# A change to a kernel

A Trainium2 kernel in raw Bass. Each change is traced through the code before it is run; then its result is given, and at the end why.

## The inputs

From the reference program:

~~~python
kernel_name = 'mk_decoder_postln_d1_seqx_r8_1c3205'
~~~

The reference program's inputs, by name, type and shape:

~~~text
x: float32 [4, 256, 256]
ctx_512: float32 [4, 256, 64]
L0_attn_W_qkv: float32 [256, 768]
L0_attn_W_out: float32 [256, 256]
L0_attn_b_out: float32 [256]
L0_xattn_Wq: float32 [64, 64]
L0_xattn_Wk: float32 [64, 64]
L0_xattn_gamma_raw: float32 []
L0_ffn_gate_w: float32 [8, 256]
L0_ffn_w_gate: float32 [8, 128, 256]
L0_ffn_w_up: float32 [8, 128, 256]
L0_ffn_w_down: float32 [8, 256, 128]
L0_ffn_sh_gate: float32 [256, 256]
L0_ffn_sh_up: float32 [256, 256]
L0_ffn_sh_down: float32 [256, 256]
L0_ffn_se_gate_w: float32 [1, 256]
~~~

## The kernel

This version passes the check below. Parts that the changes do not touch are left out, as marked.

~~~python
from contextlib import ExitStack
import concourse.bass as bass
from concourse import mybir
F32 = mybir.dt.float32
BF16 = mybir.dt.bfloat16
I32 = mybir.dt.int32
U32 = mybir.dt.uint32
ALU = mybir.AluOpType
ACT = mybir.ActivationFunctionType
AX = mybir.AxisListType
P = 128
FP8_MAX = 448.0
# ... lines 13 to 19 left out
def decoder_layer(nc, x, ctx_512, W_qkv, W_out, b_out, Wq, Wk, gamma_raw, gate_w, w_gate, w_up, w_down,
                  sh_gate, sh_up, sh_down, se_gate_w, out):
    B, S, C = x.shape
    TOK = B * S
    NT = TOK // P
    QT = S // P
    KC = C // P
    NH = 16
    HD = C // NH
    HG = P // HD
# ... lines 30 to 32 left out
    TOPK = max(1, int(S * TOP_K_RATIO))
    ROUNDS = (TOPK + 7) // 8
# ... lines 35 to 37 left out
    NF = NE + NS
    NW = NE + 1
    SLOT = 32
    NG = NH // 4
    ER = 8
    NSF = KC * QT * HG // 2
    assert HM == P and QT == 2 and KC == 2 and D == 64
    es = ExitStack()
    with es:
# ... lines 47 to 67 left out
        headmask = sb("headmask", [P, HG])
        sel = sb("sel", [P, NH, P], BF16)
        iota = sb("iota", [P, NE])
        warm = sb("warm", [P, 4 * P], BF16)
# ... lines 72 to 76 left out
        sim = sb("sim", [P, NT, S])
# ... lines 78 to 82 left out
        gam = sb("gam", [P, 5])
        qkraw = sb("qkraw", [P, 2, KC, TOK])
        vraw = sb("vraw", [P, NT, C])
# ... lines 86 to 95 left out
        k8 = sb("k8", [P, KC, S], BF16)
        q8 = sb("q8", [P, 2, KC, S], BF16)
        kmask = sb("kmask", [P, 2, NH, S], BF16)
        v8 = sb("v8", [P, 2, QT, NH, SLOT])
        negm = sb("negm", [P, QT, NH])
# ... lines 101 to 104 left out
        rsum = sb("rsum", [P, QT, NH])
        attn = place_qkv[:, NG * S:NG * S + QT * C].rearrange("p (t c) -> p t c", t=QT)
        aT = sb("aT", [P, KC, S])
        pre1 = sb("pre1", [P, QT, C])
# ... lines 109 to 138 left out
        bank = {n: es.enter_context(nc.psum_tensor(n, [P, 512], F32))
                for n in ("SA0", "SA1", "ST0", "ST1", "AV0", "AV1", "MG", "MU")}
# ... lines 141 to 143 left out
        def plan(key, name):
            place[key] = (name, count[name])
            count[name] += 1
        four = ("AV0", "AV1", "MG", "MU")
        NWT = 3 * KC * NF // 4
        NWG = 2 * KC * NF // 4
        plan(("cw",), "SA0")
        plan(("ct", 0), "SA1")
        plan(("cq", 0, 0), "SA0")
        plan(("cq", 1, 0), "ST0")
        plan(("sim", 0), "SA1")
        plan(("sim", 1), "SA0")
# ... lines 156 to 163 stand in the diff
            plan(key, four[n % 4])
        for n in range(4):
            plan(("mx", n), "ST1")
        for b in range(B):
            for h in range(NH):
                plan(("st", b, h), ("ST0", "ST1")[h % 2])
            plan(("av", b, 0), "AV0")
            plan(("av", b, 1), "AV0")
        for b in range(2):
            for i in range(NSF):
                plan(("s", b, i), ("SA0", "SA1")[i % 2])
            plan(("mT", b), "SA0")
        for b in range(B):
            if 1 < b + 1 < B:
                plan(("mT", b + 1), "SA0")
            plan(("at", b), "SA0")
            plan(("avt", b, 1), "SA1")
            if b + 2 < B:
                for i in range(NSF):
                    plan(("s", b + 2, i), ("SA0", "SA1")[i % 2])
        for b in range(B):
            for name in ("avt", "aT", "op", "x2t", "rt", "cT"):
                plan((name, b, 0) if name == "avt" else (name, b), "AV1")
        plan(("gw",), "MG")
        for n in range(NWG, NWT):
            plan(("wt", n), ("MU", "MG")[n % 2])
        for b in range(B):
            for f in range(NF // 2):
                plan(("g", b, f), "MG")
                plan(("u", b, f), "MU")
            for t in range(QT):
                plan(("y", b, t), (("MG", "MU") if b + 1 < B else ("SA0", "SA1"))[t])
# ... lines 196 to 205 left out
        def full(eng, key):
            name, n = place[key]
            eng.wait_ge(filled[name], n + 1)
            return bank[name]
# ... lines 210 to 219 left out
        bias_added = sem("bias_added")
        gate_exp = sem("gamma_exp")
        tanh_done, topk_step, adj_done = sem("tanh_done"), sem("topk_step"), sem("adj_done")
# ... lines 223 to 226 left out
        quantized = [sem(f"quantized_{n}") for n in "qkv"]
        km_done = [sem(f"kmask{g}_done") for g in range(KC)]
        sums_done = sem("rounder_sums_done")
        warm_set = sem("warm_set")
# ... lines 231 to 239 left out
        yo_done, out_done = sem("yo_done"), [sem(f"out_done{i}") for i in range(2)]
        dve_step = sem("dve_step")
        NP2 = NF // 2
        block = es.enter_context(nc.Block())
        @block.sync
        def _(sp):
# ... lines 246 to 268 left out
            for b in range(B + 1):
                if b < B:
# ... lines 271 to 273 left out
                    if b >= 1:
                        sp.wait_ge(hid_done, NP2 * b)
                    sp.dma_start(cb[:, :, :], comb_dram[b:b + 1].broadcast_to((P, NW, S))).then_inc(cb_done, 16)
                if b >= 1:
                    for t in range(QT):
                        sp.wait_ge(yo_done, QT * (b - 1) + t + 1)
# ... lines 280 to 284 left out
        def _(pool):
# ... lines 286 to 292 left out
            pool.memset(headmask[:], 1.0).then_inc(const_step, 1)
# ... lines 294 to 297 left out
            pool.affine_select(out=headmask[:], in_=headmask[:], compare_op=ALU.is_ge, fill=0.0, base=0,
                               pattern=[[-HD, HG]], channel_multiplier=1).then_inc(const_step, 1)
            pool.affine_select(out=sel[:], in_=sel[:], compare_op=ALU.not_equal, fill=1.0, base=0,
                               pattern=[[-1, NH], [0, P]], channel_multiplier=1).then_inc(const_step, 1)
            pool.wait_ge(const_step, 6)
            pool.affine_select(out=headmask[:], in_=headmask[:], compare_op=ALU.is_ge, fill=0.0, base=HD - 1,
                               pattern=[[HD, HG]], channel_multiplier=-1).then_inc(consts, 1)
            pool.affine_select(out=sel[:], in_=sel[:], compare_op=ALU.not_equal, fill=1.0, base=-NH,
                               pattern=[[-1, NH], [0, P]], channel_multiplier=1).then_inc(consts, 1)
# ... lines 307 to 313 left out
            def on_grid(b, kind):
# ... lines 315 to 318 left out
                if kind == 2:
                    if b >= 2:
                        full(pool, ("av", b - 2, 1))
                    dst, form = v8[:, b % 2, :, :, 0:HD], dict(t=QT, h=NH)
                    a, c = (m[:, 2, :].rearrange("p (t h d) -> p t h d", **form) for m in (qs, qm))
                else:
                    if kind == 0 and b >= 2:
                        full(pool, ("st", b - 2, NH - 1))
                    if kind == 1:
                        for g in range(KC):
                            pool.wait_ge(km_done[g], HG * b)
                    dst = q8[:, b % 2] if kind == 0 else k8[:, :, :]
                    a, c = (m[:, kind, :].rearrange("p (k s) -> p k s", k=KC) for m in (qs, qm))
                pool.tensor_tensor(dst, a, c, ALU.subtract).then_inc(quantized[kind], 1)
            def inv_std(i, n, first=0, last=QT):
                pool.wait_ge(ve_s[i], n)
                pool.tensor_tensor(rstd[:, i, first:last], vare[:, i, first:last], halfneg[:, first:last], ALU.pow).then_inc(rstd_s[i], 1)
            def weigh_hidden(b, f):
# ... lines 337 to 343 left out
                n = b * NP2 + f
# ... lines 345 to 352 left out
            on_grid(0, 2)
            on_grid(1, 2)
            pool.wait_ge(ld_small, 32)
            for n in range(4):
                full(pool, ("xt", n))
            for t in range(NT):
                pool.tensor_tensor(x_sb[:, t, :], x_sb[:, t, :], bout[:], ALU.add).then_inc(bias_added, 1)
# ... lines 360 to 365 stand in the diff
                inv_std(1, b + 1)
# ... lines 367 to 374 stand in the diff
                inv_std(2, QT * (B - 1) + t + 1, t, t + 1)
        @block.scalar
        def _(act):
            def context_across(hf):
                src = full(act, ("ct", hf))
                release(act.copy(ctxT[0:D, hf * 512:(hf + 1) * 512], src[0:D, :]), ("ct", hf))
            def context_qk(hf):
# ... lines 382 to 384 left out
            def similarities(b):
                src = full(act, ("sim", b))
                release(act.mul(sim[:, QT * b:QT * (b + 1), :], src[:, :].rearrange("p (t s) -> p t s", t=QT), SIM_SCALE), ("sim", b))
# ... lines 388 to 394 left out
            def tanh_sim(b):
                read_out(act, ("sim", b))
                if b >= 1:
                    act.wait_ge(adj_done, QT * b)
                act.activation(sig[:, :, :], sim[:, QT * b:QT * (b + 1), :], ACT.Tanh, scale=0.5).then_inc(tanh_done, 1)
            def scale_qkv(b, kind):
                act.wait_ge(scales_done, 2 if kind < 2 else 3)
                if b >= 1:
                    act.wait_ge(quantized[kind], b)
                src = qkraw[:, kind, :, b * S:(b + 1) * S] if kind < 2 else vraw[:, QT * b:QT * (b + 1), :]
                act.activation(qs[:, kind, :].rearrange("p (t s) -> p t s", t=2), src, ACT.Copy,
                               scale=inv3[:, kind:kind + 1]).then_inc(scaled[kind], 1)
            def weights_out(n):
                src = full(act, ("wt", n))
                dst = (place_t[:, 0:KC * NF * P], place_t[:, KC * NF * P:2 * KC * NF * P],
                       wdT[:].rearrange("p f c -> p (f c)"))[n // (NWT // 3)]
                m = n % (NWT // 3)
                release(act.copy(dst[:, m * 512:(m + 1) * 512], src[:, :]), ("wt", n))
            def values_out(n):
                src = full(act, ("v", n))
                release(act.copy(vraw[:, 2 * n:2 * n + 2, :], src[:, :].rearrange("p (t c) -> p t c", t=2)), ("v", n))
            def spread_keys(b, g, first=0, last=HG):
                if first == 0:
                    act.wait_ge(consts, 9)
                    act.wait_ge(quantized[1], b + 1)
                    if b >= 2:
                        full(act, ("st", b - 2, NH - 1))
                for h in range(first, last):
                    act.activation(kmask[:, b % 2, g * HG + h, :], k8[:, g, :], ACT.Copy,
                                   scale=headmask[:, h:h + 1]).then_inc(km_done[g], 1)
            def exponentials(b, first, last):
                for h in range(first, last):
                    src = full(act, ("st", b, h))
                    grp = (b * NH + h) // 4 - ER // 4
                    if grp >= 0 and grp % 2 == 0:
                        act.wait_ge(av_half, grp // 2 + 1)
                    elif grp >= 0:
                        full(act, ("av", grp // NG, grp % NG // 2))
                    release(act.activation(expo[:, h % ER, :, :], src[:, :].rearrange("p (t s) -> p t s", t=QT), ACT.Exp,
                                           scale=cexp[:, 0:1]), ("st", b, h))
            def attended(b, i):
                src = full(act, ("av", b, i))
                if b >= 1 and i == 0:
                    full(act, ("avt", b - 1, QT - 1))
                release(act.copy(avT[:, 2 * i:2 * i + 2, :], src[:, :].rearrange("p (g s) -> p g s", g=2)), ("av", b, i))
            def silus(b, f):
                n = b * NP2 + f
                src = full(act, ("g", b, f))
                if n >= 2:
# ... lines 444 to 449 stand in the diff
            context_across(0)
            context_qk(0)
            x_across(0)
            similarities(0)
            qk_out(0)
            similarities(1)
            qk_out(1)
            x_across(2)
            act.wait_ge(ld_small, 32)
            act.activation(gam[:, 0:1], graw[:, :], ACT.Exp, scale=-1.0).then_inc(gate_exp, 1)
            for n in range(2, 8):
                qk_out(n)
# ... lines 462 to 490 stand in the diff
            for b in range(B):
                nxt, second = b + 1 < B, b + 2 < B
                if second:
                    scale_qkv(b + 2, 1)
                if nxt:
                    exponentials(b + 1, 0, 4)
                if second:
                    scale_qkv(b + 2, 0)
# ... lines 499 to 502 left out
                if b == 0:
                    src = full(act, ("gw",))
                    release(act.copy(gwT[:, :, :], src[:, 0:KC * 16].rearrange("p (k n) -> p k n", k=KC)[:, :, 0:NW]), ("gw",))
                    weights_out(NWG)
                    weights_out(NWG + 1)
                if nxt:
                    exponentials(b + 1, 4, 8)
                    tanh_sim(b + 1)
                if second:
                    scale_qkv(b + 2, 2)
                if b == 0:
                    weights_out(NWG + 2)
                if nxt:
                    exponentials(b + 1, 8, 12)
                    attended(b + 1, 0)
# ... lines 518 to 542 stand in the diff
        def _(dve):
            steps = [0]
            def step(ins):
                ins.then_inc(dve_step, 1)
                steps[0] += 1
                return steps[0]
            def after(n):
                dve.wait_ge(dve_step, n)
            dve.memset(warm[:], 0.0).then_inc(warm_set, 1)
            for e in range(NE):
                dve.memset(iota[:, e:e + 1], float(e))
            def topk_rounds(b, first, last):
# ... lines 555 to 560 stand in the diff
                            dve.wait_ge(topk_step, base + 4 * (r - 1) + 3 + t)
                        src = work[:, t, :] if r else sim[:, QT * b + t, :]
                        dve.max(top8[:, t, :], src).then_inc(topk_step, 1)
                    if r + 1 < ROUNDS:
                        for t in range(QT):
                            dve.wait_ge(topk_step, base + 4 * r + 1 + t)
                            src = work[:, t, :] if r else sim[:, QT * b + t, :]
                            dve.match_replace(work[:, t, :], top8[:, t, :], src, LOWEST).then_inc(topk_step, 1)
            def adjacency(b):
                dve.wait_ge(tanh_done, b + 1)
                after(gamma_step)
                n = step(dve.tensor_scalar(sig[:, :, :], sig[:, :, :], gam[:, 3:4], gam[:, 3:4], ALU.mult, ALU.add))
                dve.wait_ge(topk_step, (b + 1) * (4 * ROUNDS - 2))
                after(n)
                least = (TOPK - 1) % 8
                for t in range(QT):
                    dve.scalar_tensor_tensor(out=adj[:, t, :], in0=sim[:, QT * b + t, :], scalar=top8[:, t, least:least + 1],
                                             in1=sig[:, t, :], op0=ALU.is_ge, op1=ALU.mult).then_inc(adj_done, 1)
# ... lines 579 to 582 left out
            def gamma_factors():
                dve.wait_ge(gate_exp, 1)
                n = step(dve.tensor_scalar(gam[:, 1:2], gam[:, 0:1], 1.0, None, ALU.add))
                after(n)
                n = step(dve.reciprocal(gam[:, 2:3], gam[:, 1:2]))
                after(n)
                step(dve.tensor_scalar(gam[:, 3:4], gam[:, 2:3], 0.25, None, ALU.mult))
                return step(dve.tensor_scalar(gam[:, 4:5], gam[:, 2:3], -1.0, 2.0, ALU.mult, ALU.add))
            def x_across(n):
                src = full(dve, ("xt", n))
                release(dve.tensor_copy(xT[:, n % 2, (n // 2) * 512:(n // 2 + 1) * 512], src[:, :]), ("xt", n))
            def abs_max(kind, j, key, src):
                read_out(dve, key)
                return step(dve.tensor_reduce(amax[:, kind, j:j + 1], src, AX.X, ALU.max, apply_absolute_value=True))
            def rounders(b, kind):
                dve.wait_ge(scaled[kind], b + 1)
                n = step(dve.tensor_scalar(qm[:, kind, :].bitcast(I32), qs[:, kind, :].bitcast(I32), EXPONENT_BITS, None,
                                           ALU.bitwise_and))
# ... lines 601 to 618 stand in the diff
                    g, t, hp = i // (2 * HG // 2), (i // (HG // 2)) % 2, i % (HG // 2)
                    h = g * HG + 2 * hp
                    src = full(dve, ("s", b, i))
                    release(dve.tensor_reduce(negm[:, t, h:h + 2], src[:, :].rearrange("p (h s) -> p h s", h=2), AX.X,
                                              ALU.max, negate=True), ("s", b, i))
            def split_maxima(b):
                read_out(dve, ("s", b, NSF - 1))
                read_out(dve, ("s", b, NSF - 2))
                if b >= 1:
                    full(dve, ("mT", b - 1))
                dve.tensor_copy(mparts[:, :, 0:NH], negm[:, :, :]).then_inc(mparts_done, 1)
                dve.wait_ge(mparts_done, 2 * b + 1)
                dve.tensor_tensor(mparts[:, :, NH:2 * NH], negm[:, :, :], mparts[:, :, 0:NH], ALU.subtract).then_inc(mparts_done, 1)
            def maxima_across(b):
                src = full(dve, ("mT", b))
                if b >= 2:
                    full(dve, ("st", b - 2, NH - 1))
# ... lines 636 to 645 left out
            def heads_out(b):
                for t in range(QT):
                    src = full(dve, ("avt", b, t))[:, :].rearrange("p (h s) -> p h s", h=NH)
                    n = step(dve.reciprocal(rsum[:, t, :], src[:, :, HD]))
                    after(n)
                    n = step(dve.tensor_scalar(rsum[:, t, :], rsum[:, t, :], scale3[:, 2:3], None, ALU.mult))
                    after(n)
                    if b >= 1 and t == 0:
                        full(dve, ("aT", b - 1))
                    release(dve.tensor_tensor(attn[:, t, :].rearrange("p (h d) -> p h d", h=NH), src[:, :, 0:HD],
                                              rsum[:, t, :].unsqueeze(2).broadcast_to((P, NH, HD)), ALU.mult), ("avt", b, t))
# ... lines 657 to 662 stand in the diff
                statistics(0, pre1)
            def residual2(b):
                dve.wait_ge(rstd_s[0], b + 1)
                n = step(dve.tensor_scalar(rg[:, :], rstd[:, 0, :], gam[:, 4:5], None, ALU.mult))
                after(n)
                for t in range(QT):
                    n = step(dve.tensor_scalar(pre1[:, t, :], pre1[:, t, :], mv[:, 0, t, 0:1], rg[:, t:t + 1],
                                               ALU.subtract, ALU.mult))
# ... lines 671 to 680 left out
            def hidden(b, f):
                n = b * NP2 + f
                dve.wait_ge(emptied["MG"], place[("g", b, f)][1] + 1)
                if n >= 2:
                    dve.wait_ge(hid_done, n - 1)
                src = full(dve, ("u", b, f))
                release(dve.tensor_tensor(hid1[:, n % 2, :, :], src[:, :].rearrange("p (f s) -> p f s", f=2),
                                          silu[:, n % 2, :, :], ALU.mult), ("u", b, f))
            def experts_out(b, t):
                src = full(dve, ("y", b, t))
                release(dve.tensor_tensor(pre1[:, t, :], src[:, 0:C], x2[:, b % 2, t, :], ALU.add), ("y", b, t))
                read_out(dve, ("y", b, t))
                statistics(2, pre1, [t])
                dve.wait_ge(rstd_s[2], QT * b + t + 1)
                if b >= 2:
                    dve.wait_ge(out_done[b % 2], 16 * QT * (b // 2))
                dve.tensor_scalar(yo[:, b % 2, t, :], pre1[:, t, :], mv[:, 2, t, 0:1], rstd[:, 2, t:t + 1],
                                  ALU.subtract, ALU.mult).then_inc(yo_done, 1)
            def router_scores(b):
                src = full(dve, ("rt", b))[:, 0:QT * 16].rearrange("p (t n) -> p t n", t=QT)
                release(dve.tensor_copy(rsc[:, :, :], src[:, :, 0:NW]), ("rt", b))
                read_out(dve, ("rt", b))
                for t in range(QT):
                    n = step(dve.max(rtop[:, t, :], rsc[:, t, 0:NE]))
                dve.tensor_copy(rarg[:, :, 1], rsc[:, :, NE]).then_inc(rarg_done, 1)
                after(n)
                dve.tensor_tensor(rarg[:, :, 0], rtop[:, :, 0], rtop[:, :, 1], ALU.subtract).then_inc(rarg_done, 1)
                for t in range(QT):
                    n = step(dve.max_index(ridx[:, t, :], rtop[:, t, :], rsc[:, t, 0:NE]))
                after(n)
                return step(dve.tensor_copy(ridf[:, :, :], ridx[:, :, 0:2]))
            def router_weights(b, found):
# ... lines 713 to 715 left out
                after(found)
                after(n)
                for t in range(QT):
                    for j in range(2):
                        w = rw[:, t, 0:1] if j == 0 else rw2[:, t, 0:1]
                        n = step(dve.tensor_scalar(hot[:, t, j, :], iota[:, :], ridf[:, t, j:j + 1], w, ALU.is_equal, ALU.mult))
                after(n)
                if b >= 1:
                    full(dve, ("cT", b - 1))
# ... lines 725 to 738 stand in the diff
            src = full(dve, ("mx", 0))
            release(dve.tensor_reduce(gmax[:, :], src[0:2, 0:P], AX.X, ALU.max), ("mx", 0))
            read_out(dve, ("mx", 0))
            dve.tensor_scalar(gdiag[:, :], ident[0:2, 0:2], gmax[:, 0:1], None, ALU.mult).then_inc(gmax_done, 1)
            m = abs_max(2, 0, ("v", 0), vraw[:, 0:2, :].rearrange("p t c -> p (t c)"))
            src = full(dve, ("mx", 1))
            release(dve.tensor_scalar(scale3[:, 0:2], src[:, 0:2], 1.0 / FP8_MAX, None, ALU.mult), ("mx", 1))
            read_out(dve, ("mx", 1))
            dve.reciprocal(inv3[:, 0:2], scale3[:, 0:2]).then_inc(scales_done, 1)
# ... lines 748 to 793 stand in the diff
                    rounders(b + 2, 0)
                residual2(b)
# ... lines 796 to 832 stand in the diff
        def _(pe):
            def transposes(key, pieces):
                dst = begin_fill(pe, key)
                for put, src in pieces:
                    ins = pe.transpose(put(dst), src, ident[0:src.shape[0], 0:src.shape[0]])
                end_fill(ins, key)
            def context_across(hf):
                pe.wait_ge(ld_ctx[hf], 16)
                transposes(("ct", hf), [(lambda d, j=j: d[0:D, j * P:(j + 1) * P], ctx_sb[:, 4 * hf + j, :]) for j in range(4)])
# ... lines 842 to 846 left out
            def similarities(b):
                read_out(pe, ("cq", 1, b // 2))
                read_out(pe, ("cq", 0, b // 2))
                dst = begin_fill(pe, ("sim", b))
                for t in range(QT):
                    tok = (QT * b + t) * P
                    ins = pe.matmul(dst[:, t * S:(t + 1) * S], qkcT[:, 0, tok:tok + P], qkcT[:, 1, b * S:(b + 1) * S], start=True, stop=True)
                end_fill(ins, ("sim", b))
# ... lines 855 to 868 left out
            def values(n):
                if n == 0:
                    pe.wait_ge(ld_wv, 16)
                dst = begin_fill(pe, ("v", n))
                for i in range(2):
                    tok = (2 * n + i) * P
                    for k in range(KC):
                        ins = pe.matmul(dst[:, i * C:(i + 1) * C], xT[:, k, tok:tok + P], wqkv[:, k, 2 * C:3 * C],
                                        start=(k == 0), stop=(k == KC - 1))
                end_fill(ins, ("v", n))
# ... lines 879 to 890 left out
            def adjacency_transposes(b):
                pe.wait_ge(adj_done, QT * (b + 1))
                transposes(("at", b), [(lambda d, i=i, j=j: d[:, i * S + j * P:i * S + (j + 1) * P], adj[:, j, i * P:(i + 1) * P])
                                       for i in range(QT) for j in range(QT)])
            def query_scores(b, first, last):
                if first == 0:
                    pe.wait_ge(quantized[0], b + 1)
                for i in range(first, last):
                    g, t, hp = i // (2 * HG // 2), (i // (HG // 2)) % 2, i % (HG // 2)
                    if t == 0:
                        pe.wait_ge(km_done[g], HG * b + 2 * hp + 2)
                    h = g * HG + 2 * hp
                    dst = begin_fill(pe, ("s", b, i))
                    end_fill(pe.matmul(dst[:, :], q8[:, b % 2, g, t * P:(t + 1) * P], kmask[:, b % 2, h:h + 2, :],
                                       start=True, stop=True), ("s", b, i))
# ... lines 906 to 912 left out
            def key_scores(b, h):
                dst = begin_fill(pe, ("st", b, h))
                for t in range(QT):
                    pe.matmul(dst[:, t * S:(t + 1) * S], kmask[:, b % 2, h, t * P:(t + 1) * P], q8[:, b % 2, h // HG, :],
                              start=True, stop=False)
                    ins = pe.matmul(dst[:, t * S:(t + 1) * S], sel[:, h, :], mT[:, b % 2, :], start=False, stop=True)
                end_fill(ins, ("st", b, h))
            def attend(b, grp):
                key = ("av", b, grp // 2)
                dst = begin_fill(pe, key) if grp % 2 == 0 else bank[place[key][0]]
                if grp == 0:
                    pe.wait_ge(quantized[2], b + 1)
                for h in range(4 * grp + 2, 4 * grp + 4):
                    read_out(pe, ("st", b, h))
# ... lines 927 to 961 left out
            def experts_out(b, t, first, last):
                key = ("y", b, t)
                dst = begin_fill(pe, key) if first == 0 else bank[place[key][0]]
                if b == 0 and t == 0 and first == 0:
                    read_out(pe, ("wt", NWT - 1))
                    read_out(pe, ("wt", NWT - 2))
                for f in range(2 * first, 2 * last):
                    if t == 0 and f % 2 == 0:
                        pe.wait_ge(hid_done, NP2 * b + f // 2 + 1)
                    ins = pe.matmul(dst[:, 0:C], hid[:, f, t * P:(t + 1) * P], wdT[:, f, :],
                                    start=(f == 0), stop=(f == NF - 1))
                if last == NP2:
                    end_fill(ins, key)
            def tokens_across(b):
                pe.wait_ge(x2_done, QT * (b + 1))
                transposes(("x2t", b), [(lambda d, k=k, t=t: d[:, k * S + t * P:k * S + (t + 1) * P], x2[:, b % 2, t, k * P:(k + 1) * P])
                                        for k in range(KC) for t in range(QT)])
# ... lines 979 to 986 left out
            def route_across(b):
                pe.wait_ge(comb_done, 2 * (b + 1))
                transposes(("cT", b), [(lambda d, t=t: d[0:NW, t * P:(t + 1) * P], comb[:, t, :]) for t in range(QT)])
# ... lines 990 to 993 left out
            pe.wait_ge(warm_set, 1)
            for n in range(WARM):
                pe.matmul(bank["SA0"][:, :], warm[:, 0:P], warm[:, :], start=True, stop=True)
# ... lines 997 to 999 left out
            context_across(0)
# ... lines 1001 to 1004 left out
            similarities(0)
            queries_keys(0)
            similarities(1)
            queries_keys(1)
            x_across(2)
            x_across(3)
            for n in range(2, 8):
# ... lines 1012 to 1037 stand in the diff
            read_out(pe, ("mT", 0))
            for grp in range(NG):
                for j in range(4):
                    key_scores(0, 4 * grp + j)
                    query_scores(1, 4 * grp + j, 4 * grp + j + 1)
                if grp > 0:
                    attend(0, grp - 1)
            attend(0, NG - 1)
            maxima_across(1)
            for b in range(B):
                nxt, second, before = b + 1 < B, b + 2 < B, b > 0
                def scores_by_keys(grp):
                    if nxt:
                        for j in range(4):
                            key_scores(b + 1, 4 * grp + j)
                def filling(n):
                    if before:
                        experts_out(b - 1, n // 2, (0, 3)[n % 2], (3, NP2)[n % 2])
                    elif n == 0:
                        pe.wait_ge(ld_gw, 32)
                        transposes(("gw",), [(lambda d, k=k: d[:, k * 16:k * 16 + NW], gw_nat[:, k * P:(k + 1) * P]) for k in range(KC)])
                        weights_across(NWG)
                    else:
                        for m in range(NWG + n, NWT if n == 3 else NWG + n + 1):
                            weights_across(m)
                heads_across(b)
                if before and nxt:
                    maxima_across(b + 1)
                filling(0)
                if nxt:
# ... lines 1068 to 1070 left out
                filling(1)
                scores_by_keys(1)
                project(b)
                adjacency_transposes(b)
                if nxt:
                    attend(b + 1, 0)
                filling(2)
                scores_by_keys(2)
# ... lines 1079 to 1101 stand in the diff
            for f in range(NP2 - 2, NP2):
                for t in range(QT):
                    experts_out(B - 1, t, f, f + 1)
_INS = ['x', 'ctx_512', 'L0_attn_W_qkv', 'L0_attn_W_out', 'L0_attn_b_out', 'L0_xattn_Wq', 'L0_xattn_Wk',
        'L0_xattn_gamma_raw', 'L0_ffn_gate_w', 'L0_ffn_w_gate', 'L0_ffn_w_up', 'L0_ffn_w_down',
        'L0_ffn_sh_gate', 'L0_ffn_sh_up', 'L0_ffn_sh_down', 'L0_ffn_se_gate_w']
_OUTS = [((4, 256, 256), 'float32')]
def kernel(**inputs):
# ... lines 1110 to 1125 left out
~~~

## The check

Each version is built for the chip and then run in the instruction-level simulator with its race detector on. The run must end, and the outputs must be finite and agree with the reference within bounds. A version can fail by a data race, a semaphore race, a deadlock, NaN or inf, wrong values, a read of memory that it has not written, or a refusal by the build. The simulator fills memory that was never written with NaN and refuses most reads of bytes that still belong to an earlier tile.

## Change 1, to the kernel above

~~~diff
--- before.py
+++ after.py
@@ -156,8 +156,8 @@
         plan(("ct", 1), "SA1")
         plan(("cq", 0, 1), "SA0")
         plan(("cq", 1, 1), "ST0")
-        plan(("sim", 2), "SA1")
-        plan(("sim", 3), "SA0")
+        plan(("sim", 2), "ST0")
+        plan(("sim", 3), "ST0")
         early = [("xt", 0), ("xt", 1), ("qk", 0), ("qk", 1), ("xt", 2), ("xt", 3)]
         early += [("qk", n) for n in range(2, 8)] + [("v", n) for n in range(4)] + [("wt", n) for n in range(NWG)]
         for n, key in enumerate(early):
@@ -360,6 +360,8 @@
             for b in range(B):
                 if b + 2 < B:
                     on_grid(b + 2, 1)
+                if b > 0:
+                    inv_std(2, QT * (b - 1) + 1, 0, 1)
                 inv_std(0, b + 1)
                 if b + 2 < B:
                     on_grid(b + 2, 0)
@@ -367,8 +369,7 @@
                 if b + 2 < B:
                     on_grid(b + 2, 2)
                 if b > 0:
-                    for t in range(QT):
-                        inv_std(2, QT * (b - 1) + t + 1, t, t + 1)
+                    inv_std(2, QT * b, 1, QT)
                 for f in range(NP2):
                     weigh_hidden(b, f)
             for t in range(QT):
@@ -444,6 +445,8 @@
                     read_out(act, ("u", (n - 2) // NP2, (n - 2) % NP2))
                 release(act.activation(silu[:, n % 2, :, :], src[:, :].rearrange("p (f s) -> p f s", f=2),
                                        ACT.Silu), ("g", b, f))
+            act.wait_ge(warm_set, 1)
+            act.activation(gam[:, 1:2], warm[:, 0:1], ACT.Exp)
             act.wait_ge(consts, 2)
             src = full(act, ("cw",))
             release(act.copy(wcT[0:D, :, 0:D], src[0:D, 0:2 * D].rearrange("p (k d) -> p k d", k=2)), ("cw",))
@@ -462,29 +465,36 @@
                 if n == 4:
                     tanh_sim(0)
             values_out(0)
-            values_out(1)
+            context_across(1)
             scale_qkv(0, 1)
             scale_qkv(0, 0)
-            values_out(2)
-            values_out(3)
-            context_across(1)
+            for n in range(1, 4):
+                values_out(n)
             spread_keys(0, 1, 0, 4)
+            scale_qkv(1, 1)
             context_qk(1)
             spread_keys(0, 1, 4, HG)
-            scale_qkv(1, 1)
             similarities(2)
             similarities(3)
+            weights_out(0)
+            weights_out(1)
+            scale_qkv(0, 2)
             scale_qkv(1, 0)
-            scale_qkv(0, 2)
-            for n in range(NWG):
+            weights_out(2)
+            weights_out(3)
+            spread_keys(1, 0, 0, 4)
+            weights_out(4)
+            weights_out(5)
+            spread_keys(1, 0, 4, HG)
+            for n in range(6, NWG):
                 weights_out(n)
-                if n == 3:
-                    spread_keys(1, 0)
-            spread_keys(1, 1, 0, 4)
             scale_qkv(1, 2)
+            spread_keys(1, 1, 0, 2)
             exponentials(0, 0, 4)
-            spread_keys(1, 1, 4, HG)
-            exponentials(0, 4, 12)
+            spread_keys(1, 1, 2, 5)
+            exponentials(0, 4, 8)
+            spread_keys(1, 1, 5, HG)
+            exponentials(0, 8, 12)
             attended(0, 0)
             exponentials(0, 12, NH)
             attended(0, 1)
@@ -518,25 +528,27 @@
                 if b == 0:
                     weights_out(NWG + 3)
                     weights_out(NWG + 4)
-                if second:
-                    spread_keys(b + 2, 0)
-                if nxt:
-                    exponentials(b + 1, 12, NH)
+                if second and b > 0:
+                    spread_keys(b + 2, 0, 0, 4)
                 src = full(act, ("x2t", b))
                 release(act.copy(x2T[:, b % 2, :, :], src[:, :].rearrange("p (k s) -> p k s", k=KC)), ("x2t", b))
                 if nxt:
-                    attended(b + 1, 1)
-                if second:
-                    spread_keys(b + 2, 1, 0, 4)
-                silus(b, 0)
+                    exponentials(b + 1, 12, 14)
                 act.wait_ge(rarg_done, 2 * (b + 1))
                 act.activation(rtanh[:, :, :], rarg[:, :, :], ACT.Tanh, scale=0.5).then_inc(rtanh_done, 1)
-                if second:
-                    spread_keys(b + 2, 1, 4, HG)
+                if nxt:
+                    exponentials(b + 1, 14, NH)
+                if second and b > 0:
+                    spread_keys(b + 2, 0, 4, HG)
+                if nxt:
+                    attended(b + 1, 1)
                 src = full(act, ("cT", b))
                 if b >= 1:
                     act.wait_ge(comb_written, 16 * b)
                 release(act.copy(combT[:, :], src[0:NW, 0:S]), ("cT", b))
+                silus(b, 0)
+                if second:
+                    spread_keys(b + 2, 1)
                 for f in range(1, NP2):
                     silus(b, f)
         @block.vector
@@ -555,6 +567,8 @@
                 base = b * (4 * ROUNDS - 2)
                 if first == 0:
                     read_out(dve, ("sim", b))
+                    if b >= 1:
+                        dve.wait_ge(adj_done, QT * b)
                 for r in range(first, last):
                     for t in range(QT):
                         if r > 0:
@@ -601,18 +615,21 @@
                 after(n)
                 dve.tensor_scalar(qm[:, kind, :], qm[:, kind, :], E4M3_LEAST_NORMAL, E4M3_ROUNDER,
                                   ALU.max, ALU.mult).then_inc(rounders_done[kind], 1)
-            def quantize_keys():
+            def quantize_first():
                 rounders(0, 1)
+                rounders(0, 0)
                 dve.wait_ge(rounders_done[1], 1)
                 n = step(dve.tensor_tensor(qs[:, 1, :], qs[:, 1, :], qm[:, 1, :], ALU.add))
                 after(n)
                 dve.tensor_tensor(k8[:, :, :], qs[:, 1, :].rearrange("p (k s) -> p k s", k=KC),
                                   qm[:, 1, :].rearrange("p (k s) -> p k s", k=KC), ALU.subtract).then_inc(quantized[1], 1)
-            def spread_keys(first, last):
+            def spread_keys(b, first, last):
                 dve.wait_ge(consts, 9)
-                dve.wait_ge(quantized[1], 1)
+                dve.wait_ge(quantized[1], b + 1)
+                if b >= 2:
+                    full(dve, ("st", b - 2, NH - 1))
                 for h in range(first, last):
-                    dve.tensor_scalar(kmask[:, 0, h, :], k8[:, 0, :], headmask[:, h:h + 1], None,
+                    dve.tensor_scalar(kmask[:, b % 2, h, :], k8[:, 0, :], headmask[:, h:h + 1], None,
                                       ALU.mult).then_inc(km_done[0], 1)
             def row_maxima(b, first, last):
                 for i in range(first, last):
@@ -657,6 +674,8 @@
             def residual1(b):
                 src = full(dve, ("op", b))
                 dve.wait_ge(bias_added, NT)
+                if b >= 1:
+                    dve.wait_ge(yo_done, QT * (b - 1) + 1)
                 release(dve.tensor_tensor(pre1[:, :, :], src[:, :].rearrange("p (t c) -> p t c", t=QT),
                                           x_sb[:, QT * b:QT * (b + 1), :], ALU.add), ("op", b))
                 read_out(dve, ("op", b))
@@ -725,14 +744,14 @@
                 dve.tensor_copy(comb[:, :, NE], rw[:, :, 1]).then_inc(comb_done, 1)
                 dve.tensor_tensor(comb[:, :, 0:NE], hot[:, :, 0, :], hot[:, :, 1, :], ALU.add).then_inc(comb_done, 1)
             x_across(1)
-            topk_rounds(0, 0, 1)
+            topk_rounds(0, 0, 3)
             x_across(3)
             for n in range(8):
                 hf, kind, g = n // 4, (n // 2) % 2, n % 2
                 m = abs_max(kind, 2 * hf + g, ("qk", n), qkraw[:, kind, g, hf * 512:(hf + 1) * 512])
-                if n < 5:
-                    topk_rounds(0, n + 1, n + 2)
-                if n == 5:
+                if n < 3:
+                    topk_rounds(0, n + 3, n + 4)
+                if n == 4:
                     gamma_step = gamma_factors()
             after(m)
             dve.tensor_reduce(amax3[:, 0:2], amax[:, 0:2, :], AX.X, ALU.max).then_inc(amax_done, 1)
@@ -748,46 +767,50 @@
             n = step(dve.tensor_scalar(cexp[:, :], scale3[:, 0:1], HD ** -0.5, None, ALU.mult))
             after(n)
             dve.tensor_scalar(cexp[:, :], cexp[:, :], scale3[:, 1:2], None, ALU.mult).then_inc(scales_done, 1)
+            quantize_first()
+            spread_keys(0, 0, 4)
             m = abs_max(2, 1, ("v", 1), vraw[:, 2:4, :].rearrange("p t c -> p (t c)"))
-            quantize_keys()
-            rounders(0, 0)
-            spread_keys(0, 4)
-            for n in range(2, 4):
-                m = abs_max(2, n, ("v", n), vraw[:, 2 * n:2 * n + 2, :].rearrange("p t c -> p (t c)"))
+            row_maxima(0, 0, 1)
+            m = abs_max(2, 2, ("v", 2), vraw[:, 4:6, :].rearrange("p t c -> p (t c)"))
+            spread_keys(0, 4, HG)
+            m = abs_max(2, 3, ("v", 3), vraw[:, 6:8, :].rearrange("p t c -> p (t c)"))
             after(m)
             dve.tensor_reduce(amax3[:, 2:3], amax[:, 2, :], AX.X, ALU.max).then_inc(amax_done, 1)
-            spread_keys(4, HG)
-            rounders(1, 1)
-            row_maxima(0, 0, 2)
+            row_maxima(0, 1, 2)
             src = full(dve, ("mx", 2))
             release(dve.tensor_reduce(gmaxv[:, :], src[0:1, 0:P], AX.X, ALU.max), ("mx", 2))
-            row_maxima(0, 2, 4)
+            row_maxima(0, 2, 3)
+            rounders(1, 1)
             src = full(dve, ("mx", 3))
             release(dve.tensor_scalar(scale3[:, 2:3], src[:, 0:1], 1.0 / FP8_MAX, None, ALU.mult), ("mx", 3))
             read_out(dve, ("mx", 3))
             dve.reciprocal(inv3[:, 2:3], scale3[:, 2:3]).then_inc(scales_done, 1)
-            row_maxima(0, 4, 7)
+            row_maxima(0, 3, 7)
+            rounders(0, 2)
             rounders(1, 0)
-            rounders(0, 2)
             row_maxima(0, 7, NSF)
             split_maxima(0)
             maxima_across(0)
             rounders(1, 2)
             row_maxima(1, 0, NSF)
             split_maxima(1)
-            topk_rounds(0, 6, ROUNDS)
+            topk_rounds(0, 6, 7)
             maxima_across(1)
-            adjacency(0)
             for b in range(B):
                 nxt, second, before = b + 1 < B, b + 2 < B, b > 0
-                cuts = (0, 2, 3, 4, 5) if b == 0 else (0, 4, 6, 8, ROUNDS)
+                cuts = (0, 1, 5) if b == 0 else (0, 4, 6)
                 if before and nxt:
                     maxima_across(b + 1)
                 heads_out(b)
                 if second:
                     rounders(b + 2, 1)
+                if b == 0:
+                    topk_rounds(0, 7, ROUNDS)
+                    adjacency(0)
                 if nxt:
                     topk_rounds(b + 1, cuts[0], cuts[1])
+                if before:
+                    experts_out(b - 1, 0)
                 residual1(b)
                 adjacency_sum(b)
                 if second:
@@ -796,37 +819,29 @@
                 norm2(b)
                 if second:
                     rounders(b + 2, 2)
-                if nxt:
-                    topk_rounds(b + 1, cuts[1], cuts[2])
-                if before:
-                    experts_out(b - 1, 0)
-                if nxt:
-                    topk_rounds(b + 1, cuts[2], cuts[3])
+                if b == 0:
+                    spread_keys(b + 2, 0, HG)
+                found = router_scores(b)
+                if nxt:
+                    topk_rounds(b + 1, cuts[1], cuts[1] + 1)
+                router_weights(b, found)
                 if before:
                     experts_out(b - 1, 1)
-                found = router_scores(b)
+                if nxt:
+                    topk_rounds(b + 1, cuts[1] + 1, cuts[2])
+                for f in range(NP2):
+                    if second:
+                        row_maxima(b + 2, 3 * f, 3 * f + 2)
+                    hidden(b, f)
+                    if second:
+                        row_maxima(b + 2, 3 * f + 2, 3 * f + 3 if f + 1 < NP2 else NSF)
+                    if nxt and f + 1 < NP2:
+                        topk_rounds(b + 1, cuts[2] + f, cuts[2] + f + 1)
                 if second:
-                    row_maxima(b + 2, 0, 2)
-                router_weights(b, found)
-                hidden(b, 0)
-                if nxt:
-                    topk_rounds(b + 1, cuts[3], cuts[4])
-                if second:
-                    row_maxima(b + 2, 2, 5)
-                hidden(b, 1)
-                if nxt:
-                    topk_rounds(b + 1, cuts[4], ROUNDS)
+                    split_maxima(b + 2)
+                if nxt:
+                    topk_rounds(b + 1, cuts[2] + NP2 - 1, ROUNDS)
                     adjacency(b + 1)
-                if second:
-                    row_maxima(b + 2, 5, 8)
-                hidden(b, 2)
-                if second:
-                    row_maxima(b + 2, 8, 12)
-                hidden(b, 3)
-                if second:
-                    row_maxima(b + 2, 12, NSF)
-                    split_maxima(b + 2)
-                hidden(b, 4)
             for t in range(QT):
                 experts_out(B - 1, t)
         @block.tensor
@@ -1012,26 +1027,26 @@
                 queries_keys(n)
             values(0)
             great_transpose(0, amax3[:, 0:2])
-            values(1)
+            context_across(1)
             pe.wait_ge(gmax_done, 1)
             pe.wait_ge(consts, 7)
             dst = begin_fill(pe, ("mx", 1))
             end_fill(pe.matmul(dst[:, 0:2], ones[0:2, :], gdiag[:, :], start=True, stop=True), ("mx", 1))
-            values(2)
-            values(3)
-            context_across(1)
+            for n in range(1, 4):
+                values(n)
             context_qk(1)
+            query_scores(0, 0, 2)
             great_transpose(2, amax3[:, 2:3])
             similarities(2)
-            similarities(3)
-            query_scores(0, 0, 2)
+            query_scores(0, 2, 3)
             read_out(pe, ("mx", 2))
             dst = begin_fill(pe, ("mx", 3))
             end_fill(pe.matmul(dst[:, 0:1], ones[0:1, :], gmaxv[:, :], start=True, stop=True), ("mx", 3))
+            similarities(3)
             for n in range(NWG):
                 weights_across(n)
-                query_scores(0, 2 + n, 3 + n)
-            query_scores(0, 2 + NWG, NSF)
+                query_scores(0, 3 + n, 4 + n)
+            query_scores(0, 3 + NWG, NSF)
             maxima_across(0)
             for n in range(NWG):
                 read_out(pe, ("wt", n))
@@ -1079,23 +1094,22 @@
                 if nxt:
                     attend(b + 1, 1)
                 filling(3)
+                tokens_across(b)
                 scores_by_keys(3)
-                if nxt:
-                    attend(b + 1, 2)
-                tokens_across(b)
-                if nxt:
-                    attend(b + 1, 3)
                 if b == 0:
                     read_out(pe, ("gw",))
                 route(b)
-                cuts = (0, 2, 5, 8, 12, NSF)
+                if nxt:
+                    attend(b + 1, 2)
+                    attend(b + 1, 3)
+                route_across(b)
                 for f in range(NP2):
                     experts_in(b, f, "g", wgT)
                     if second:
-                        query_scores(b + 2, cuts[f], cuts[f + 1])
-                    if f == 1:
-                        route_across(b)
+                        query_scores(b + 2, 3 * f, 3 * f + 2)
                     experts_in(b, f, "u", wuT)
+                    if second:
+                        query_scores(b + 2, 3 * f + 2, 3 * f + 3 if f + 1 < NP2 else NSF)
                     if not nxt and f >= 2:
                         for t in range(QT):
                             experts_out(b, t, f - 2, f - 1)
~~~

### Trace

1. Hunks in the diff's order.
   - `sim` 2 and 3 move from SA1/SA0 to ST0 in the plan.
   - Pool: the `inv_std(2, ...)` for t=0 moves ahead of `inv_std(0, b + 1)`. The t=1 one stays late, as `inv_std(2, QT * b, 1, QT)`.
   - ACT start: a new Exp of `warm[:, 0:1]` into `gam[:, 1:2]`.
   - ACT early part: `context_across(1)`, scales, key spreads, similarities, weight copies and exponentials are reordered.
   - ACT loop: batch 2's group 0 spread leaves ACT; x2t, rarg tanh, cT and `silus(b, 0)` are reordered.
   - `topk_rounds` gains a wait on `adj_done`.
   - `quantize_first` also runs `rounders(0, 0)`; DVE `spread_keys` takes `b`.
   - `residual1` gains a wait on `yo_done`.
   - DVE main order, top-k cuts, and row maxima spread around `hidden`.
   - PE early order and loop order.

2. Bank order. ST0 now reads cq(1,0), cq(1,1), sim2, sim3, then st of even h. PE issues `context_qk(1)`, `similarities(2)`, `similarities(3)`, then `key_scores(0, ...)`, which matches. SA1 reads ct0, sim0, ct1, s(0,1); SA0 reads cw, cq(0,0), sim1, cq(0,1), s(0,0). PE puts `query_scores(0, 0, 2)` after `context_qk(1)`, which matches. AV1 is planned avt, aT, op, x2t, rt, cT; PE still gives x2t, rt, cT in that order. MG and MU are unchanged.

3. The new Exp. Does anything order its write of `gam[:, 1:2]` with DVE's write there? DVE runs `dve.wait_ge(gate_exp, 1)` first. `gate_exp` comes from a later ACT activation, and the Trainium skill's TensorE page calls ACT's queue strict FIFO, with waits and many operations between. `act.wait_ge(warm_set, 1)` covers the `warm` read. Both operands are SBUF [128,1], legal for ACT. This ordering closes through `gate_exp`.

4. Early deadlock walk. DVE's `quantize_first` needs scaled[1] and scaled[0]. ACT gives both after `context_across(1)`, whose ct1 PE fills after `great_transpose(0, ...)`, before mx 1. `scales_done` 2 needs mx 1, which PE issues without any further ACT step.
   - `row_maxima(0, 0, 1)` needs s(0,0): cq(0,1) emptied by ACT `context_qk(1)`. ACT first passes `spread_keys(0, 1, 0, 4)` and `scale_qkv(1, 1)`, both needing quantized[1]=1, already given by DVE.
   - s(0,0) needs km_done[0] ≥ 2 and s(0,1) needs 4; `spread_keys(0, 0, 4)` gives 4. s(0,2) needs 6, and `spread_keys(0, 4, HG)` stands ahead of the DVE mx 2 step. s(0,2)'s bank SA0 is emptied by `row_maxima(0, 0, 1)`.
   - mx 3 waits for mx 2 to be read, which DVE does before `row_maxima(0, 2, 3)`. No cycle.

5. Weights loop on PE. s3 to s6 come with wt0 to wt3, whose banks ACT empties by `values_out`. DVE `row_maxima(0, 3, 7)` therefore ends, then `rounders(0, 2)` (scaled[2]; `scales_done` 3 is already incremented) and `rounders(1, 0)`. ACT `spread_keys(1, 0, 0, 4)` needs quantized[1]=2: Pool's `on_grid(1, 1)` with km_done 8 in both groups, met by DVE spreads and ACT's `spread_keys(0, 1, ...)`. Pool's order of the first grids is left out; rounders (1,1), (0,2), (1,0) all complete without waiting for any of them beyond batch 0's `quantized[0]` and `quantized[1]`.

6. Score interleave of batch 1. s(1,8) needs km_done[1] ≥ 10: `spread_keys(1, 1, 0, 2)` gives 10. s(1,9) needs 12: `(1, 1, 2, 5)` gives 13 after exponentials 0 to 3. s(1,10) needs 14: `(1, 1, 5, HG)` follows exponentials 4 to 7, whose scores PE filled in grp 1. Exponential 8 needs `av_half` ≥ 1, from `attend(0, 0)` at the end of grp 1. It progresses.

7. km_done is raised by two engines. Group 0: batch 0 DVE, batch 1 ACT, batch 2 DVE, batch 3 ACT. Could increments of two batches mix? Each spread waits `quantized[1]` ≥ b+1, and `on_grid(b, 1)` waits `km_done[g]` ≥ HG*b, so batches are ordered. `kmask[:, 0]` is rewritten on DVE after `full(dve, ("st", b - 2, NH - 1))`, PE's last read of batch 0.

8. `pre1`. DVE `experts_out(b-1, 0)` now runs before `residual1(b)` overwrites `pre1`. At b=1 the wait is yo_done ≥ 1, the tensor_scalar that last reads t=0; at b=3 it is 5, which also covers t=1 of batch 1. `experts_out(b-1, 1)` writes `pre1[:, 1, :]` after `norm2(b)` and both router steps, as its place was before. `x2` alternates by b%2.
   Does Pool block? Pool meets `on_grid(b+2, 1)`, t=0, `inv_std(0)`, `on_grid(b+2, 0)`, `inv_std(1)`, `on_grid(b+2, 2)`, t=1. DVE produces rounders 1, experts 0, residual1, rounders 0, residual2/norm2, rounders 2, experts 1: the same order. The counts are 2(b-1)+1 and 2b, as before.

9. Loop, ACT against PE. PE runs `tokens_across(b)` before `scores_by_keys(3)`; ACT copies x2t, then exponentials 12 and 13. Exponential 12 needs av(b+1,0) full, from `attend(b+1, 1)` earlier. st14 and st15 then find their banks empty, so PE reaches `route(b)`. DVE `router_scores` raises `rarg_done`, which releases the tanh; exponentials 14 and 15 allow `attend(b+1, 3)`, then `attended(b+1, 1)`. `route_across` needs comb, made from rtanh, already issued. cT precedes `silus(b, 0)` on both sides.
   At b=0, `tanh_sim(1)` needs adj_done ≥ 2: `adjacency(0)` is in DVE's iteration 0 before `residual1(0)`, while its own inputs are earlier. It closes.

10. Expert loop. NF//2 is 5 (old code names `hidden(b, 4)`) and NSF is 16. f=0: PE g, s0, s1, u, s2; DVE s0, s1, hidden, s2. f=2: s6, s7, then s8. f=4: s12, s13, then s14, s15. s8 needs group 1 keys, which ACT spreads after `silus(b, 0)` and before `silus(b, 1)`. u(b,0) needs y(b-1,1) emptied by `experts_out(b-1, 1)`, ahead of `hidden`. No cycle.

11. Top-k. Batch 0: 0-2, 3, 4, 5, 6, 7 to the end. Batch 1: 0, 1, 2-4, 5 to 8, 9 on. Later ones: 0-3, 4, 5, 6 to 9, 10 on. Would round 9 exceed ROUNDS? TOP_K_RATIO is left out; the old cuts end with `8, ROUNDS`, which suggests more than 8, and the new ones fit exactly 10. This cannot be settled from printed lines. `adj_done` ≥ QT*b is met by an earlier DVE adjacency, so that wait cannot hang; it guards `top8`.
    `gamma_factors` at n=4 still follows ACT's Exp, which precedes `qk_out(2)`.

12. Weighing. No failure was found. The riskiest access is `residual1`'s early overwrite of `pre1`, closed by `dve.wait_ge(yo_done, QT * (b - 1) + 1)`; the remaining doubts are ROUNDS, the left-out Pool order and the statistics scratch. The forecast is a pass.

Verdict before the run: it passes the check (chance of passing: 83 in 100).

### Result

The version passed the check.

## Why change 1 passed

A near version failed with a data race:

~~~text
RaceCondition: Single-core race (core 0)
WRITE(pre1) without proper synchronization with prior op READ(pre1) which is DVE instruction #288, but this WRITE is only synchronized with DVE instructions through #287.
Prior Instruction I-1367 : DVE TensorScalarPtr wait:S[rstd2_done]>=1 out=[dt.float32@yo_set:[[1024, 128], [1, 256]]] in=[dt.float32@pre1_set:[[512, 128], [1, 256]], dt.float32@mv_set+8:[[12, 128], [1, 1]], dt.float32@rstd_set+4:[[6, 128], [1, 1]]] op0=AluOpType.subtract reverse0=False op1=AluOpType.mult reverse1=False apply_transpose=False is_tensor_scalar_addr=False is_scalar_tensor_tensor=False is_tensor_tensor_scan=False negate_second_output=False  update:S[yo_done]++1
[cut]
~~~

From that version to this one:

~~~diff
--- before.py
+++ after.py
@@ -675,4 +675,6 @@
                 src = full(dve, ("op", b))
                 dve.wait_ge(bias_added, NT)
+                if b >= 1:
+                    dve.wait_ge(yo_done, QT * (b - 1) + 1)
                 release(dve.tensor_tensor(pre1[:, :, :], src[:, :].rearrange("p (t c) -> p t c", t=QT),
                                           x_sb[:, QT * b:QT * (b + 1), :], ALU.add), ("op", b))
~~~

The likeliest break is `pre1`. The change moves `experts_out(b - 1, 0)` ahead of `residual1(b)`. Its last instruction reads `pre1[:, 0, :]` into `yo` and increments `yo_done`. `residual1(b)` then writes all of `pre1`; its `full(dve, ("op", b))` and `bias_added` waits follow PE and Pool, and do not wait for that read to finish.

The added `dve.wait_ge(yo_done, QT * (b - 1) + 1)` does. At b=1 it asks for 1, at b=2 for 3 and at b=3 for 5, each reached only when that t=0 read completes.

The near version lacks only this wait. Its message names a read of `pre1` into `yo`, with `wait:S[rstd2_done]>=1` and `update:S[yo_done]++1`: batch 0, t=0. The write is ordered through #287, one short of #288. The message does not print the writer; it is likely `residual1(1)`.

The rule comes from the message: a later DVE write needs synchronization with an earlier DVE read, program order being insufficient. The vector engine page warns of the same kind for read-after-write without a semaphore; the Trainium skill does not measure this write-after-read, so the chip effect is not run.

Before the change, `experts_out(b - 1, 0)` followed `residual1(b)`, so the next overwrite came an iteration later, likely after DVE waits such as `after(found)`.

The trace in hindsight. The forecast was right, and step 8 decided it: it named the early overwrite of `pre1` and the `yo_done` wait, with counts 1 at b=1 and 5 at b=3.

Step 8 is false in "as its place was before": the old code ran `experts_out(b - 1, 1)` ahead of `found = router_scores(b)`; the new code runs it after `router_weights(b, found)`.

Step 11 left ROUNDS open and guessed at it from the old cuts. For later batches the new cuts place round 9 at f=3 and leave 10 on for the tail, so the pass makes at least 10 rounds likely but does not print the value. The left-out Pool order and `statistics` code, doubts in steps 5 and 12, caused no failure in this run.

To carry over. When a change moves a reader of a buffer just ahead of a same-engine overwrite of it, check that the overwrite stands behind a wait that shows that reader's own last instruction complete, or behind an explicit drain, and recount the wait for each trip.
